# A change to a kernel

A Trainium2 kernel in raw Bass. Each change is traced through the code before it is run; then its result is given, and at the end why.

## The inputs

From the reference program:

~~~python
kernel_name = 'mk_metaformer_d1_conv_nhwc128_r2_3d5edc'
_drawn_inputs = setup_inputs
def setup_inputs(seed: int=0):
    np.random.seed(seed)
    _w = jnp.asarray
    def _rec_inputs():
        import jax
        import jax.numpy as jnp
        _gk = jax.random.key(seed)
        x = -0.0003972 + 0.9999 * jax.random.normal(jax.random.fold_in(_gk, 1), (1, 160, 160, 64), jnp.float32)
        return x
    x = _rec_inputs()
    def _L0_conv_setup():
        import jax, jax.numpy as jnp
        import numpy as np
        B, N, D, H, DH = (1, 160, 64, 4, 32)
        INNER = H * DH
        key = jax.random.key(seed)
        ks = jax.random.split(key, 7)
        sd = D ** (-0.5)
        return {'pairwise_repr': jax.random.normal(ks[0], (B, N, N, D), dtype=jnp.float32), 'mask': jnp.ones((B, N), dtype=bool), 'Wq': jax.random.normal(ks[1], (D, INNER), dtype=jnp.float32) * sd, 'Wk': jax.random.normal(ks[2], (D, INNER), dtype=jnp.float32) * sd, 'Wv': jax.random.normal(ks[3], (D, INNER), dtype=jnp.float32) * sd, 'Wg': jax.random.normal(ks[4], (D, INNER), dtype=jnp.float32) * sd, 'Wo': jax.random.normal(ks[5], (INNER, D), dtype=jnp.float32) * INNER ** (-0.5), 'Wb': jax.random.normal(ks[6], (D, H), dtype=jnp.float32) * sd}
    _L0_conv_all = _L0_conv_setup()
    _L0_conv_in = {k: v for k, v in _L0_conv_all.items() if k in ('mask', 'Wq', 'Wk', 'Wv', 'Wg', 'Wo', 'Wb')}
    del _L0_conv_all
    def _L0_ffn_setup():
        import jax, jax.numpy as jnp
        import numpy as np
        B, N, D, C, E, K = (8, 4096, 64, 64, 8, 2)
        key = jax.random.key(seed)
        k0, k1, k2 = jax.random.split(key, 3)
        x = jax.random.normal(k0, (B, N, D), dtype=jnp.float32)
        router_w = jax.random.normal(k1, (D, E), dtype=jnp.float32) * 0.05
        router_b = jnp.zeros((E,), dtype=jnp.float32)
        expert_w = jax.random.normal(k2, (E, D, C), dtype=jnp.float32) * (1.0 / np.sqrt(D))
        expert_b = jnp.zeros((E, C), dtype=jnp.float32)
        return {'x': x, 'router_w': router_w, 'router_b': router_b, 'expert_w': expert_w, 'expert_b': expert_b}
    _L0_ffn_all = _L0_ffn_setup()
    _L0_ffn_in = {k: v for k, v in _L0_ffn_all.items() if k in ('router_w', 'router_b', 'expert_w', 'expert_b')}
    del _L0_ffn_all
    return {'x': x, 'L0_conv_mask': _L0_conv_in['mask'], 'L0_conv_Wq': _L0_conv_in['Wq'], 'L0_conv_Wk': _L0_conv_in['Wk'], 'L0_conv_Wv': _L0_conv_in['Wv'], 'L0_conv_Wg': _L0_conv_in['Wg'], 'L0_conv_Wo': _L0_conv_in['Wo'], 'L0_conv_Wb': _L0_conv_in['Wb'], 'L0_ffn_router_w': _L0_ffn_in['router_w'], 'L0_ffn_router_b': _L0_ffn_in['router_b'], 'L0_ffn_expert_w': _L0_ffn_in['expert_w'], 'L0_ffn_expert_b': _L0_ffn_in['expert_b']}
def setup_inputs(seed=0):
    import zlib
    import numpy as np
    out = dict(_drawn_inputs(seed))
    spreads = {'L0_ffn_router_b': (0.0, 0.1), 'L0_ffn_expert_b': (0.0, 0.1)}
    factors = {}
    for name, (base, spread) in spreads.items():
        noise = np.random.default_rng([zlib.crc32(name.encode()), seed]).standard_normal(out[name].shape)
        drawn = base * np.exp(spread * noise) if base else spread * noise
        out[name] = jnp.asarray(drawn.astype(out[name].dtype))
    for name, factor in factors.items():
        out[name] = (out[name] * factor).astype(out[name].dtype)
    return out
~~~

## The kernel

This version passes the check below. Parts that the changes do not touch are left out, as marked.

~~~python
from contextlib import ExitStack
import concourse.bass as bass
from concourse import mybir
ALU = mybir.AluOpType
ACT = mybir.ActivationFunctionType
AX = mybir.AxisListType
F32 = mybir.dt.float32
F16 = mybir.dt.float16
P = 128
N = 160
D = 64
H = 4
DH = 32
E = 8
RG = 4
TG = RG * N
T = TG // P
GROUPS = N // RG
REST = N - P
CH = TG // 2
NT = H + 1
UP = 16.0
SCALE = DH ** -0.5
EPS1, EPS2 = 1e-6, 1e-5
FAR = 1e30
ROOT_D = float(D) ** 0.5
def need(eng, sem, value):
    if isinstance(value, int) and value <= 0:
        return
    eng.wait_ge(sem, value)
def build(nc, x, WqT, WkT, Wv, Wg, Wo, Wb, router_w, router_b, expert_w, expert_b, mask, out):
    with ExitStack() as ctx:
        def sb(name, shape, dt=F32):
            return ctx.enter_context(nc.sbuf_tensor(name, shape, dt))
        def sem(name):
            return ctx.enter_context(nc.semaphore(name))
        ps_scores = [[ctx.enter_context(nc.psum_tensor(f"ps_scores{a}{b}", [P, 512], F32))
                      for b in range(2)] for a in range(2)]
        ps_y = ctx.enter_context(nc.psum_tensor("ps_y", [P, 512], F32))
        ps_pt = ctx.enter_context(nc.psum_tensor("ps_pt", [P, 512], F32))
        ps_o = ctx.enter_context(nc.psum_tensor("ps_o", [P, 512], F32))
        ps_m = ctx.enter_context(nc.psum_tensor("ps_m", [P, 512], F32))
        ps_m16 = ps_m[:].bitcast(F16)
# ... lines 44 to 47 left out
        eps1, eps2 = sb("eps1", [P, T]), sb("eps2", [P, T])
        order = sb("order", [P, T, E])
# ... lines 50 to 57 left out
        rb = sb("rb", [P, T, E])
# ... lines 59 to 78 left out
        xs_mask = [sb(f"xs_mask{a}", [P, TG], F16) for a in range(2)]
        b_stage = [sb(f"b_stage{a}", [P, N]) for a in range(2)]
        xs = [sb(f"xs{a}", [P, TG], F16) for a in range(2)]
        y_hi = [sb(f"y_hi{c}", [P, H, CH], F16) for c in range(2)]
        y_lo = [sb(f"y_lo{c}", [P, H, CH], F16) for c in range(2)]
        v_main = [sb(f"v_main{a}", [P, RG, P]) for a in range(2)]
# ... lines 85 to 91 stand in the diff
        pn_main = [sb(f"pn_main{a}", [P, H, P]) for a in range(2)]
        pn_rest = [sb(f"pn_rest{a}", [P, H, REST]) for a in range(2)]
# ... lines 94 to 96 left out
        og = sb("og", [P, TG])
# ... lines 98 to 100 left out
        xs2 = sb("xs2", [P, T, P], F16)
        lg = sb("lg", [P, T, E])
        rt = sb("rt", [P, 8, T, E])
        rs = sb("rs", [P, 12, T])
        coef = sb("coef", [P, T, E])
        c_stack = sb("c_stack", [P, P], F16)
        c_t = sb("c_t", [P, P], F16)
# ... lines 108 to 115 left out
        wprep, gprod_done, w_ready = sem("wprep"), sem("gprod_done"), sem("w_ready")
        x_loaded = [sem(f"x_loaded{a}") for a in range(2)]
        sq_done, sq2_done = sem("sq_done"), sem("sq2_done")
        lnA, lnP, lnS, hi_ready, lo_ready = sem("lnA"), sem("lnP"), sem("lnS"), sem("hi_ready"), sem("lo_ready")
        t1_done, xs_made, b_done, b_evac = sem("t1_done"), sem("xs_made"), sem("b_done"), sem("b_evac")
        xs_kept = [sem(f"xs_kept{a}") for a in range(2)]
        b_written = [sem(f"b_written{a}") for a in range(2)]
# ... lines 123 to 129 stand in the diff
        g_done, g_evac = sem("g_done"), sem("g_evac")
        av_done, og_done, ogh_done, ogl_done = sem("av_done"), sem("og_done"), sem("ogh_done"), sem("ogl_done")
        wo_done, x1_done = sem("wo_done"), sem("x1_done")
        ln2A, ln2P, ln2S, hi2_ready, lo2_ready = sem("ln2A"), sem("ln2P"), sem("ln2S"), sem("hi2_ready"), sem("lo2_ready")
        t2_done, xs2_done = sem("t2_done"), sem("xs2_done")
        rt_done, lg_done, rt_step, rt_exp = sem("rt_done"), sem("lg_done"), sem("rt_step"), sem("rt_exp")
        c_ready, ct_done, ct_evac = sem("c_ready"), sem("ct_done"), sem("ct_evac")
        e_done, prod_done, mix_step, cb_done, yall_done, res_done = (
            sem("e_done"), sem("prod_done"), sem("mix_step"), sem("cb_done"), sem("yall_done"), sem("res_done"))
        res_stored = [sem(f"res_stored{a}") for a in range(2)]
        x_flat = x.rearrange("a r j d -> (a r j d)")
        out_flat = out.rearrange("a r j d -> (a r j d)")
        b_flat = b_dram.rearrange("r h j -> (r h j)")
        tokens = lambda flat, start: flat[bass.ds(start, TG * D)].rearrange("(p t d) -> p t d", p=P, t=T)
# ... lines 144 to 151 stand in the diff
            step(1, 1, 1, 1, 0)
            pairs_loop(eng, lambda n, a: step(n, a, 1, 1, 1), 2, GROUPS)
# ... lines 154 to 166 stand in the diff
            ld = lambda dst, src: sp.dma_start(dst, src).then_inc(w_loaded, 16)
            for half_ in range(2):
# ... lines 169 to 171 left out
                ld(w_raw[rows, X0:X0 + 512].rearrange("p (e c) -> p e c", e=E), expert_w.rearrange("e d c -> d e c"))
# ... lines 173 to 244 left out
        def _(pool):
# ... lines 246 to 262 left out
            def ln_scale(g, a, sums, step, eps, own):
# ... lines 264 to 274 left out
            def norm_main(g, r):
                a = r % 2
                pool.wait_ge(rinv_done, 4 * g + r + 1)
                need(pool, beta_done, 4 * g + r - 1)
                pool.tensor_tensor(pn_main[a][:], probs[a][:, 0:H, 0:P],
                                   rinv[a][:, 0:H].unsqueeze(2).broadcast_to([P, H, P]), ALU.mult).then_inc(pnm_done, 1)
            def og_low(g, r):
                pool.wait_ge(ogh_done, 4 * g + r + 1)
                pool.tensor_tensor(og_lo[:, N * r:N * r + N], og[:, N * r:N * r + N], og_hi[:, N * r:N * r + N],
                                   ALU.subtract).then_inc(ogl_done, 1)
            def mix(g, t):
                a, b = t % 2, 15 * g + 3 * t
                pool.wait_ge(prod_done, 5 * g + t + 1)
                pool.tensor_tensor(add1[a][:], prod[a][:, 0:4, :], prod[a][:, 4:8, :], ALU.add).then_inc(mix_step, 1)
                pool.wait_ge(mix_step, b + 1)
                pool.tensor_tensor(add2[a][:], add1[a][:, 0:2, :], add1[a][:, 2:4, :], ALU.add).then_inc(mix_step, 1)
                pool.wait_ge(mix_step, b + 2)
                if t == 0:
# ... lines 293 to 313 stand in the diff
            def square(g, a, src_done, sums, own):
                act.wait_ge(src_done, 3 * g + 3)
                need(act, sums, g - 1)
                act.activation(sq[a][:], xc[a][:], ACT.Square).then_inc(own, 1)
            def high(g, a, scaled, transposed, before, own):
                act.wait_ge(scaled, 3 * g + 3)
                need(act, transposed, before)
                act.activation(hl[a][:, :, 0, :], xn[a][:], ACT.Copy, scale=ROOT_D).then_inc(own, 1)
            def make_xs(g, a):
# ... lines 323 to 325 left out
                act.activation(xs[a][:].rearrange("c (p t) -> c t p", t=T),
                               ps_m16[:, 0:TG].rearrange("c (t p) -> c t p", t=T), ACT.Copy).then_inc(xs_made, 1)
            def phase1(n, a, g0, g1, g2):
                if g0: square(n, a, lnA, lnS, sq_done)
                if g2: make_xs(n - 2, a)
                if g1: high(n - 1, 1 - a, lnP, t1_done, n - 2, hi_ready)
# ... lines 332 to 343 stand in the diff
                act.wait_ge(alpha_done, q + 1)
                need(act, av_done, q - 1)
                act.activation(pt_main[a][:, :, 0:P], ps_pt[:].rearrange("j (h i) -> j h i", h=H),
                               ACT.Copy).then_inc(ptm_done, 1)
            def pt_beta(n, r):
                q, a = 4 * n + r, r % 2
                act.wait_ge(beta_done, q + 1)
                act.activation(pt_main[a][:, :, P:N], ps_o[:, N:N + P].rearrange("j (h i) -> j h i", h=H),
                               ACT.Copy).then_inc(ptb_done, 1)
                act.activation(pt_pack[a][:, 0:P], ps_o[:, N + P:N + 2 * P], ACT.Copy).then_inc(ptb_done, 1)
# ... lines 354 to 360 stand in the diff
                act.activation(og_hi[:, N * r:N * r + N], og[:, N * r:N * r + N], ACT.Copy).then_inc(ogh_done, 1)
            def keep_v(n, a):
                act.wait_ge(v_done, n + 1)
                need(act, av_done, 4 * (n - 1))
                act.activation(v_main[a][:], ps_m[:].rearrange("j (r e) -> j r e", r=RG), ACT.Copy,
                               scale=1.0 / UP).then_inc(v_evac, 1)
            def tanh_gate(n, a, c):
                act.wait_ge(g_done, 2 * n + c + 1)
# ... lines 369 to 421 stand in the diff
        @KE.vector
        def _(dve):
            made = [0]
            def prep(ins):
                ins.then_inc(wprep, 1)
# ... lines 427 to 466 left out
            def sum_squares(g, a, squared, scaled, own):
                dve.wait_ge(squared, g + 1)
                need(dve, scaled, 3 * (g - 1))
                dve.tensor_reduce(ln_s[a][:, 2, :], sq[a][:], AX.X, ALU.add).then_inc(own, 1)
            def low(g, a, high_done, own):
                dve.wait_ge(high_done, g + 1)
                dve.scalar_tensor_tensor(out=hl[a][:, :, 1, :], in0=xn[a][:], scalar=ROOT_D, in1=hl[a][:, :, 0, :],
                                         op0=ALU.mult, op1=ALU.subtract).then_inc(own, 1)
            def phase1(n, a, g0, g1, g2):
                if g2: low(n - 2, a, hi_ready, lo_ready)
                if g1: sum_squares(n - 1, 1 - a, sq_done, lnP, lnS)
                if g0:
                    dve.wait_ge(x_loaded[a], 8 * n + 16 - 8 * a)
                    center(n, a, xin, lnA, sq_done, lnP)
# ... lines 481 to 487 stand in the diff
            dve.tensor_tensor(bias_lo[:], bias32[:], bias_hi[:], ALU.subtract).then_inc(b_ready, 1)
            def row_max(n, r, u):
                a, k0, k1 = r % 2, (0, 3)[u], (3, NT)[u]
                i = 8 * n + 2 * r + u
                dve.wait_ge(s_done, i + 1)
# ... lines 493 to 500 stand in the diff
                need(dve, pnm_done, q - 1)
# ... lines 502 to 517 stand in the diff
                dve.wait_ge(g_evac, 2 * n + 2)
                need(dve, ogl_done, q - 3)
                dve.scalar_tensor_tensor(out=og[:, N * r:N * r + N], in0=gate[a][:, N * r:N * r + N], scalar=1.0,
                                         in1=ps_o[:, 0:N], op0=ALU.add, op1=ALU.mult).then_inc(og_done, 1)
            def keep_v_rest(n, a):
                dve.wait_ge(vr_done, n + 1)
                need(dve, av_done, 4 * (n - 1))
                dve.tensor_tensor(v_bd[a][:],
                                  ps_m[:, 0:RG * DH].rearrange("j (r e) -> j r e", r=RG).unsqueeze(2).broadcast_to([P, RG, H, DH]),
                                  headmask[:].unsqueeze(1).unsqueeze(3).broadcast_to([P, RG, H, DH]),
                                  ALU.mult).then_inc(vr_evac, 1)
            def attention_out(g, a):
                dve.wait_ge(wo_done, g + 1)
                dve.wait_ge(x_loaded[a], 8 * GROUPS + 8 * g + 16 - 8 * a)
                need(dve, res_done, g - 1)
                dve.scalar_tensor_tensor(out=x1[a][:], in0=ps_m[:, 0:T * D].rearrange("p (t d) -> p t d", t=T),
                                         scalar=0.5 / UP, in1=xin[a][:], op0=ALU.mult, op1=ALU.add).then_inc(x1_done, 1)
# ... lines 535 to 577 stand in the diff
                                  coef[:, t, :].unsqueeze(2).broadcast_to([P, E, D]), ALU.mult).then_inc(prod_done, 1)
            def finish(g, a):
                dve.wait_ge(cb_done, g + 1)
                dve.wait_ge(mix_step, 15 * g + 15)
                dve.tensor_tensor(yall[:], ps_m[:, 0:T * D].rearrange("p (t d) -> p t d", t=T), ymix[:], ALU.add).then_inc(yall_done, 1)
                dve.wait_ge(yall_done, g + 1)
                need(dve, res_stored[a], 8 * g - 8 * a)
# ... lines 585 to 629 stand in the diff
        @KE.tensor
        def _(pe):
# ... lines 632 to 658 left out
            def y_of(g, c, h, a):
# ... lines 660 to 666 left out
            def scores(n, r, u, a):
# ... lines 668 to 670 left out
                full, part = xs[a][:, N * r:N * r + N], xs_mask[a][:, N * r:N * r + N]
# ... lines 672 to 686 left out
            def alpha(n, r):
                q, a = 4 * n + r, r % 2
                pe.wait_ge(pnm_done, q + 1)
                need(pe, ptm_done, q)
                for h in range(H):
                    last = pe.transpose(ps_pt[:, P * h:P * h + P], pn_main[a][:, h, :], ident[:])
                last.then_inc(alpha_done, 1)
# ... lines 694 to 707 stand in the diff
                pe.wait_ge(v_evac, n + 1)
                pe.wait_ge(vr_evac, n + 1)
                need(pe, og_done, q)
                for h in range(H):
# ... lines 712 to 728 stand in the diff
                        o = ps_m[32 * h:32 * h + 32, DH * r:DH * r + DH]
                        mm(o, lhsT=cols, rhs=w_hi[:, V0 + DH * h:V0 + DH * h + DH], start=True, stop=False)
# ... lines 731 to 760 stand in the diff
                    mm(o, lhsT=og_hi[:, t:TG:T], rhs=w_hi[:, O0:O0 + D], start=True, stop=False)
# ... lines 762 to 833 stand in the diff
            run_steps(pe, step)
# ... lines 835 to 854 left out
~~~

## The check

Each version is built for the chip and then run in the instruction-level simulator with its race detector on. The run must end, and the outputs must be finite and agree with the reference within bounds. A version can fail by a data race, a semaphore race, a deadlock, NaN or inf, wrong values, a read of memory that it has not written, or a refusal by the build. The simulator fills memory that was never written with NaN and refuses most reads of bytes that still belong to an earlier tile.

## Change 1, to the kernel above

~~~diff
--- before.py
+++ after.py
@@ -85,7 +85,6 @@
         v_bd = [sb(f"v_bd{a}", [P, RG, H, DH]) for a in range(2)]
         gate = [sb(f"gate{a}", [P, TG]) for a in range(2)]
         negmax = [sb(f"negmax{a}", [P, NT]) for a in range(2)]
-        nbias = [sb(f"nbias{a}", [P, NT]) for a in range(2)]
         psum_row = [sb(f"psum_row{a}", [P, NT]) for a in range(2)]
         rinv = [sb(f"rinv{a}", [P, NT]) for a in range(2)]
         probs = [sb(f"probs{a}", [P, NT, N]) for a in range(2)]
@@ -123,7 +122,7 @@
         b_loaded, b_ready = sem("b_loaded"), sem("b_ready")
         xs_loaded = [sem(f"xs_loaded{a}") for a in range(2)]
         y_done, yhi_done, ylo_done = sem("y_done"), sem("yhi_done"), sem("ylo_done")
-        s_done, max_done, nb_done, exp_done = sem("s_done"), sem("max_done"), sem("nb_done"), sem("exp_done")
+        s_done, max_done, exp_done = sem("s_done"), sem("max_done"), sem("exp_done")
         rinv_done, pnm_done, pnr_done, tr_done = sem("rinv_done"), sem("pnm_done"), sem("pnr_done"), sem("tr_done")
         alpha_done, beta_done, ptm_done, ptb_done = sem("alpha_done"), sem("beta_done"), sem("ptm_done"), sem("ptb_done")
         v_done, v_evac, vr_done, vr_evac = sem("v_done"), sem("v_evac"), sem("vr_done"), sem("vr_evac")
@@ -144,8 +143,8 @@
         KE = ctx.enter_context(nc.Block())
         def pairs_loop(eng, body, first, end):
             with eng.Fori(0, (end - first) // 2) as i:
-                body(i * 2 + first, 0)
-                body(i * 2 + (first + 1), 1)
+                body(i * 2 + first, first % 2)
+                body(i * 2 + (first + 1), 1 - first % 2)
         N_CONST = 16 + 1 + 2
         def run_phase1(eng, step):
             step(0, 0, 1, 0, 0)
@@ -154,13 +153,16 @@
             step(GROUPS, 0, 0, 1, 1)
             step(GROUPS + 1, 1, 0, 0, 1)
         def run_steps(eng, step):
-            step(0, 0, (1, 0, 0, 1))
-            step(1, 1, (1, 1, 0, 1))
-            pairs_loop(eng, lambda n, a: step(n, a, (1, 1, 1, 1)), 2, GROUPS - 2)
-            step(GROUPS - 2, 0, (1, 1, 1, 1))
-            step(GROUPS - 1, 1, (1, 1, 1, 0))
-            step(GROUPS, 0, (0, 1, 1, 0))
-            step(GROUPS + 1, 1, (0, 0, 1, 0))
+            step(0, 0, (1, 0, 0, 0, 1))
+            step(1, 1, (1, 1, 0, 0, 1))
+            step(2, 0, (1, 1, 1, 0, 1))
+            pairs_loop(eng, lambda n, a: step(n, a, (1, 1, 1, 1, 1)), 3, GROUPS - 1)
+            step(GROUPS - 1, 1, (1, 1, 1, 1, 0))
+            step(GROUPS, 0, (0, 1, 1, 1, 0))
+            step(GROUPS + 1, 1, (0, 0, 1, 1, 0))
+            step(GROUPS + 2, 0, (0, 0, 0, 1, 0))
+        def back(n, r, k, do):
+            return (n, r - k, do[0]) if r >= k else (n - 1, r - k + RG, do[1])
         N_WLOAD = 2 * 5 + 3 + T + 3 * T + 1
         @KE.sync
         def _(sp):
@@ -293,21 +295,17 @@
                     need(pool, yall_done, g)
                 pool.tensor_tensor(ymix[:, t, :], add2[a][:, 0, :], add2[a][:, 1, :], ALU.add).then_inc(mix_step, 1)
             def step(n, a, do):
-                att, wo, ex, _ = do
-                if wo: norm_main(n - 1, 3)
-                if wo: og_low(n - 1, 2)
-                if att: norm_main(n, 0)
-                if wo: og_low(n - 1, 3)
-                if att: norm_main(n, 1)
-                if ex: mix(n - 2, 0)
-                if ex: mix(n - 2, 1)
-                if att: og_low(n, 0)
-                if att: norm_main(n, 2)
-                if ex: mix(n - 2, 2)
-                if ex: mix(n - 2, 3)
-                if ex: mix(n - 2, 4)
-                if wo: ln_scale(n - 1, (a + 1) % 2, ln2S, lo2_ready, eps2, ln2P)
-                if att: og_low(n, 1)
+                att, wo, ex, fin, _ = do
+                for r in range(RG):
+                    if wo: og_low(n - 1, r)
+                    g1, r1, on = back(n, r, 1, do)
+                    if on: norm_main(g1, r1)
+                    if r == 0 and ex: ln_scale(n - 2, a, ln2S, lo2_ready, eps2, ln2P)
+                    if r == 0 and fin: mix(n - 3, 0)
+                    if r == 1 and fin: mix(n - 3, 1)
+                    if r == 1 and fin: mix(n - 3, 2)
+                    if r == 2 and fin: mix(n - 3, 3)
+                    if r == 2 and fin: mix(n - 3, 4)
             run_steps(pool, step)
         @KE.scalar
         def _(act):
@@ -332,12 +330,12 @@
             run_phase1(act, phase1)
             def exp(n, r, u):
                 a, k0, k1 = r % 2, (0, 3)[u], (3, NT)[u]
-                act.wait_ge(nb_done, 8 * n + 2 * r + u + 1)
+                act.wait_ge(max_done, 8 * n + 2 * r + u + 1)
                 need(act, pnm_done, 4 * n + r - 1)
                 need(act, pnr_done, 2 * (4 * n + r - 1))
                 for k in range(k0, k1):
                     e = act.activation(probs[a][:, k, :], ps_scores[a][u][:, (k - k0) * N:(k - k0 + 1) * N], ACT.Exp,
-                                       bias=nbias[a][:, k:k + 1], scale=1.0 / UP, accum_out=psum_row[a][:, k:k + 1])
+                                       bias=negmax[a][:, k:k + 1], accum_out=psum_row[a][:, k:k + 1])
                 e.then_inc(exp_done, 1)
             def pt_alpha(n, r):
                 q, a = 4 * n + r, r % 2
@@ -354,7 +352,7 @@
             def y_high(g, c, h):
                 act.wait_ge(y_done, 8 * g + 4 * c + h + 1)
                 need(act, s_done, 8 * (g - 1) + 4 * (c + 1))
-                act.activation(y_hi[c][:, h, :], ps_y[:, 0:CH], ACT.Copy).then_inc(yhi_done, 1)
+                act.activation(y_hi[c][:, h, :], ps_y[:, 0:CH], ACT.Copy, scale=1.0 / UP).then_inc(yhi_done, 1)
             def og_high(n, r):
                 act.wait_ge(og_done, 4 * n + r + 1)
                 need(act, wo_done, n)
@@ -369,53 +367,43 @@
                 need(act, og_done, 4 * (n - 1))
                 act.activation(gate[a][:, CH * c:CH * c + CH], ps_m[:, 0:CH], ACT.Tanh,
                                scale=0.5 / UP).then_inc(g_evac, 1)
+            def keep_xs2(g):
+                act.wait_ge(t2_done, g + 1)
+                need(act, e_done, 5 * g)
+                act.activation(xs2[:], ps_m16[:, 0:TG].rearrange("c (t p) -> c t p", t=T), ACT.Copy).then_inc(xs2_done, 1)
+            def router_exp(g):
+                act.wait_ge(rt_step, 21 * g + 12)
+                act.activation(rs[:, 5, :], rs[:, 4, :], ACT.Exp, scale=1.0 / UP).then_inc(rt_exp, 1)
+            def keep_coef(g):
+                act.wait_ge(ct_done, g + 1)
+                act.activation(c_t[:], ps_m16[:, 0:P], ACT.Copy).then_inc(ct_evac, 1)
             def step(n, a, do):
-                att, wo, ex, more = do
-                b = 1 - a
-                if att: keep_v(n, a)
-                if att: exp(n, 0, 0)
-                if att: exp(n, 0, 1)
-                if wo: pt_alpha(n - 1, 3)
-                if att: y_high(n, 1, 0)
-                if wo: pt_beta(n - 1, 3)
-                if att: tanh_gate(n, a, 0)
-                if ex: high(n - 2, a, ln2P, t2_done, n - 2, hi2_ready)
-                if wo: og_high(n - 1, 2)
-                if att: y_high(n, 1, 1)
-                if att: tanh_gate(n, a, 1)
-                if ex:
-                    act.wait_ge(t2_done, n - 1)
-                    if not isinstance(n, int) or n > 2:
-                        act.wait_ge(e_done, 5 * (n - 2))
-                    act.activation(xs2[:], ps_m16[:, 0:TG].rearrange("c (t p) -> c t p", t=T), ACT.Copy).then_inc(xs2_done, 1)
-                if att: exp(n, 1, 0)
-                if att: exp(n, 1, 1)
-                if att: pt_alpha(n, 0)
-                if att: y_high(n, 1, 2)
-                if att: pt_beta(n, 0)
-                if wo: og_high(n - 1, 3)
-                if att: y_high(n, 1, 3)
-                if att: exp(n, 2, 0)
-                if att: exp(n, 2, 1)
-                if att: pt_alpha(n, 1)
-                if more: y_high(n + 1, 0, 0)
-                if att: pt_beta(n, 1)
-                if ex:
-                    act.wait_ge(rt_step, 21 * (n - 2) + 12)
-                    act.activation(rs[:, 5, :], rs[:, 4, :], ACT.Exp, scale=1.0 / UP).then_inc(rt_exp, 1)
-                if att: og_high(n, 0)
-                if more: y_high(n + 1, 0, 1)
-                if ex:
-                    act.wait_ge(ct_done, n - 1)
-                    act.activation(c_t[:], ps_m16[:, 0:P], ACT.Copy).then_inc(ct_evac, 1)
-                if att: exp(n, 3, 0)
-                if wo: square(n - 1, b, ln2A, ln2S, sq2_done)
-                if att: exp(n, 3, 1)
-                if att: pt_alpha(n, 2)
-                if more: y_high(n + 1, 0, 2)
-                if att: pt_beta(n, 2)
-                if att: og_high(n, 1)
-                if more: y_high(n + 1, 0, 3)
+                att, wo, ex, fin, more = do
+                for r in range(RG):
+                    g1, r1, on1 = back(n, r, 1, do)
+                    g2, r2, on2 = back(n, r, 2, do)
+                    g3, r3, on3 = back(n, r, 3, do)
+                    if on1: exp(g1, r1, 1)
+                    if r == 0 and att: keep_v(n, a)
+                    if r == 0 and ex: square(n - 2, a, ln2A, ln2S, sq2_done)
+                    if r == 2 and fin: keep_coef(n - 3)
+                    if r == 0 and att: y_high(n, 1, 0)
+                    if r == 1 and att: y_high(n, 1, 3)
+                    if r == 2 and more: y_high(n + 1, 0, 1)
+                    if att: exp(n, r, 0)
+                    if r == 2 and ex: keep_xs2(n - 2)
+                    if on2: pt_alpha(g2, r2)
+                    if r == 0 and att: y_high(n, 1, 1)
+                    if r == 2 and more: y_high(n + 1, 0, 2)
+                    if on2: pt_beta(g2, r2)
+                    if r == 0 and att: tanh_gate(n, a, 0)
+                    if r == 1 and ex: high(n - 2, a, ln2P, t2_done, n - 2, hi2_ready)
+                    if r == 0 and att: y_high(n, 1, 2)
+                    if r == 1 and more: y_high(n + 1, 0, 0)
+                    if r == 2 and more: y_high(n + 1, 0, 3)
+                    if on3: og_high(g3, r3)
+                    if r == 0 and att: tanh_gate(n, a, 1)
+                    if r == 3 and ex: router_exp(n - 2)
             for h in range(H):
                 y_high(0, 0, h)
             run_steps(act, step)
@@ -481,7 +469,7 @@
                 if g2:
                     dve.wait_ge(b_done, n - 1)
                     need(dve, b_written[a], 8 * (n - 2) - 8 * a)
-                    dve.tensor_copy(b_stage[a][:], ps_y[:, 0:N]).then_inc(b_evac, 1)
+                    dve.tensor_scalar(b_stage[a][:], ps_y[:, 0:N], 1.0 / UP, None, ALU.mult).then_inc(b_evac, 1)
             run_phase1(dve, phase1)
             dve.wait_ge(b_loaded, 16 * 5)
             prep(dve.tensor_copy(bias_hi[:], bias32[:]))
@@ -493,8 +481,6 @@
                 dve.tensor_reduce(negmax[a][:, k0:k1],
                                   ps_scores[a][u][:, 0:(k1 - k0) * N].rearrange("i (k j) -> i k j", j=N),
                                   AX.X, ALU.max, negate=True).then_inc(max_done, 1)
-                dve.wait_ge(max_done, i + 1)
-                dve.tensor_scalar(nbias[a][:, k0:k1], negmax[a][:, k0:k1], 1.0 / UP, None, ALU.mult).then_inc(nb_done, 1)
             def norm_rest(n, r):
                 q, a = 4 * n + r, r % 2
                 dve.wait_ge(exp_done, 2 * q + 2)
@@ -502,16 +488,20 @@
                 dve.reciprocal(rinv[a][:], psum_row[a][:]).then_inc(rinv_done, 1)
                 dve.wait_ge(rinv_done, q + 1)
                 need(dve, beta_done, q - 1)
+                need(dve, tr_done, q - 1)
                 dve.tensor_scalar(pn_pack[a][:], probs[a][:, H, :], rinv[a][:, H:NT], None, ALU.mult).then_inc(pnr_done, 1)
                 dve.tensor_tensor(pn_rest[a][:], probs[a][:, 0:H, P:N],
                                   rinv[a][:, 0:H].unsqueeze(2).broadcast_to([P, H, REST]), ALU.mult).then_inc(pnr_done, 1)
+            def turn_rest(n, r):
+                q, a = 4 * n + r, r % 2
                 dve.wait_ge(pnr_done, 2 * q + 1)
                 need(dve, av_done, q - 1)
                 dve.transpose(pt_pack[a][:, P:N], pn_pack[a][:, P:N]).then_inc(tr_done, 1)
             def y_low(g, c, h):
                 i = 8 * g + 4 * c + h
                 dve.wait_ge(yhi_done, i + 1)
-                dve.tensor_tensor(y_lo[c][0:D, h, :], ps_y[0:D, 0:CH], y_hi[c][0:D, h, :], ALU.subtract).then_inc(ylo_done, 1)
+                dve.scalar_tensor_tensor(out=y_lo[c][0:D, h, :], in0=ps_y[0:D, 0:CH], scalar=1.0 / UP,
+                                         in1=y_hi[c][0:D, h, :], op0=ALU.mult, op1=ALU.subtract).then_inc(ylo_done, 1)
             def gated(n, r, a):
                 q = 4 * n + r
                 dve.wait_ge(av_done, q + 1)
@@ -535,43 +525,48 @@
                 dve.wait_ge(x1_done, g + 1)
                 center(g, a, x1, ln2A, sq2_done, ln2P)
             wide = lambda v: v.unsqueeze(2).broadcast_to([P, T, E])
-            def route(g, part):
-                def then(ins, k):
-                    ins.then_inc(rt_step, 1)
-                    dve.wait_ge(rt_step, 21 * g + k)
+            def route(g, steps):
                 L, tt, red = lg[:], dve.tensor_tensor, dve.tensor_reduce
-                if part == 0:
-                    dve.wait_ge(rt_done, g + 1)
-                    tt(L, ps_m[:, 0:T * E].rearrange("p (t e) -> p t e", t=T), rb[:], ALU.add).then_inc(lg_done, 1)
-                    dve.wait_ge(lg_done, g + 1)
-                    then(red(rs[:, 0, :], L, AX.X, ALU.max), 1)
-                    then(tt(rt[:, 0], L, wide(rs[:, 0, :]), ALU.is_equal), 2)
-                    then(tt(rt[:, 1], rt[:, 0], order[:], ALU.mult), 3)
-                    then(red(rs[:, 1, :], rt[:, 1], AX.X, ALU.max), 4)
-                    then(tt(rt[:, 2], rt[:, 1], wide(rs[:, 1, :]), ALU.is_equal), 5)
-                if part == 1:
-                    then(dve.scalar_tensor_tensor(out=rt[:, 3], in0=rt[:, 2], scalar=-FAR, in1=L, op0=ALU.mult, op1=ALU.add), 6)
-                    then(red(rs[:, 2, :], rt[:, 3], AX.X, ALU.max), 7)
-                    then(tt(rt[:, 4], rt[:, 3], wide(rs[:, 2, :]), ALU.is_equal), 8)
-                    then(tt(rt[:, 5], rt[:, 4], order[:], ALU.mult), 9)
-                    then(red(rs[:, 3, :], rt[:, 5], AX.X, ALU.max), 10)
-                    then(tt(rt[:, 6], rt[:, 5], wide(rs[:, 3, :]), ALU.is_equal), 11)
-                    then(tt(rs[:, 4, :], rs[:, 2, :], rs[:, 0, :], ALU.subtract), 12)
-                if part == 2:
-                    dve.wait_ge(rt_exp, g + 1)
-                    then(dve.tensor_scalar(rs[:, 6, :], rs[:, 5, :], 1.0, None, ALU.add), 13)
-                    then(dve.reciprocal(rs[:, 7, :], rs[:, 6, :]), 14)
-                    then(tt(rs[:, 8, :], rs[:, 5, :], rs[:, 7, :], ALU.mult), 15)
-                    then(tt(rt[:, 7], rt[:, 2], wide(rs[:, 7, :]), ALU.mult), 16)
-                    then(tt(rt[:, 0], rt[:, 6], wide(rs[:, 8, :]), ALU.mult), 17)
-                    then(tt(coef[:], rt[:, 7], rt[:, 0], ALU.add), 18)
-                    flat = coef[:].rearrange("p t e -> p (t e)")
-                    then(dve.tensor_copy(c_stack[:, 0:40], flat), 19)
-                    then(tt(c_stack[:, 40:80], flat, c_stack[:, 0:40], ALU.subtract), 20)
-                    then(dve.tensor_copy(c_stack[:, 80:120], c_stack[:, 0:40]), 21)
+                flat = coef[:].rearrange("p t e -> p (t e)")
+                for k in steps:
+                    if k == 0:
+                        dve.wait_ge(rt_done, g + 1)
+                        tt(L, ps_m[:, 0:T * E].rearrange("p (t e) -> p t e", t=T), rb[:], ALU.add).then_inc(lg_done, 1)
+                        continue
+                    if k == 1:
+                        dve.wait_ge(lg_done, g + 1)
+                    else:
+                        dve.wait_ge(rt_step, 21 * g + k - 1)
+                    if k == 13:
+                        dve.wait_ge(rt_exp, g + 1)
+                    if k == 1: i = red(rs[:, 0, :], L, AX.X, ALU.max)
+                    if k == 2: i = tt(rt[:, 0], L, wide(rs[:, 0, :]), ALU.is_equal)
+                    if k == 3: i = tt(rt[:, 1], rt[:, 0], order[:], ALU.mult)
+                    if k == 4: i = red(rs[:, 1, :], rt[:, 1], AX.X, ALU.max)
+                    if k == 5: i = tt(rt[:, 2], rt[:, 1], wide(rs[:, 1, :]), ALU.is_equal)
+                    if k == 6: i = dve.scalar_tensor_tensor(out=rt[:, 3], in0=rt[:, 2], scalar=-FAR, in1=L,
+                                                            op0=ALU.mult, op1=ALU.add)
+                    if k == 7: i = red(rs[:, 2, :], rt[:, 3], AX.X, ALU.max)
+                    if k == 8: i = tt(rt[:, 4], rt[:, 3], wide(rs[:, 2, :]), ALU.is_equal)
+                    if k == 9: i = tt(rt[:, 5], rt[:, 4], order[:], ALU.mult)
+                    if k == 10: i = red(rs[:, 3, :], rt[:, 5], AX.X, ALU.max)
+                    if k == 11: i = tt(rt[:, 6], rt[:, 5], wide(rs[:, 3, :]), ALU.is_equal)
+                    if k == 12: i = tt(rs[:, 4, :], rs[:, 2, :], rs[:, 0, :], ALU.subtract)
+                    if k == 13: i = dve.tensor_scalar(rs[:, 6, :], rs[:, 5, :], 1.0, None, ALU.add)
+                    if k == 14: i = dve.reciprocal(rs[:, 7, :], rs[:, 6, :])
+                    if k == 15: i = tt(rs[:, 8, :], rs[:, 5, :], rs[:, 7, :], ALU.mult)
+                    if k == 16: i = tt(rt[:, 7], rt[:, 2], wide(rs[:, 7, :]), ALU.mult)
+                    if k == 17: i = tt(rt[:, 0], rt[:, 6], wide(rs[:, 8, :]), ALU.mult)
+                    if k == 18: i = tt(coef[:], rt[:, 7], rt[:, 0], ALU.add)
+                    if k == 19: i = dve.tensor_copy(c_stack[:, 0:40], flat)
+                    if k == 20: i = tt(c_stack[:, 40:80], flat, c_stack[:, 0:40], ALU.subtract)
+                    if k == 21: i = dve.tensor_copy(c_stack[:, 80:120], c_stack[:, 0:40])
+                    i.then_inc(rt_step, 1)
             def weigh(g, t):
                 a = t % 2
                 dve.wait_ge(e_done, 5 * g + t + 1)
+                if t == 0:
+                    dve.wait_ge(rt_step, 21 * g + 18)
                 if t >= 2:
                     dve.wait_ge(mix_step, 15 * g + 3 * (t - 2) + 1)
                 dve.tensor_tensor(prod[a][:], ps_m[:].rearrange("p (e c) -> p e c", e=E),
@@ -585,45 +580,41 @@
                 dve.scalar_tensor_tensor(out=res[a][:], in0=yall[:], scalar=1.0 / UP, in1=x1[a][:],
                                          op0=ALU.mult, op1=ALU.add).then_inc(res_done, 1)
             def step(n, a, do):
-                att, wo, ex, more = do
+                att, wo, ex, fin, more = do
                 b = 1 - a
-                if att: row_max(n, 0, 0)
-                if att: row_max(n, 0, 1)
-                if att: keep_v_rest(n, a)
-                if att: y_low(n, 1, 0)
-                if ex: low(n - 2, a, hi2_ready, lo2_ready)
-                if wo: gated(n - 1, 2, b)
-                if att: y_low(n, 1, 1)
-                if att: norm_rest(n, 0)
-                if att: row_max(n, 1, 0)
-                if att: row_max(n, 1, 1)
-                if att: y_low(n, 1, 2)
-                if ex: route(n - 2, 0)
-                if wo: gated(n - 1, 3, b)
-                if att: y_low(n, 1, 3)
-                if att: norm_rest(n, 1)
-                if att: row_max(n, 2, 0)
-                if ex: route(n - 2, 1)
-                if att: row_max(n, 2, 1)
-                if wo: attention_out(n - 1, b)
-                if more: y_low(n + 1, 0, 0)
-                if ex: route(n - 2, 2)
-                if ex: weigh(n - 2, 0)
-                if att: gated(n, 0, a)
-                if more: y_low(n + 1, 0, 1)
-                if ex: weigh(n - 2, 1)
-                if att: norm_rest(n, 2)
-                if att: row_max(n, 3, 0)
-                if att: row_max(n, 3, 1)
-                if ex: weigh(n - 2, 2)
-                if wo: sum_squares(n - 1, b, sq2_done, ln2P, ln2S)
-                if more: y_low(n + 1, 0, 2)
-                if ex: weigh(n - 2, 3)
-                if att: gated(n, 1, a)
-                if more: y_low(n + 1, 0, 3)
-                if ex: weigh(n - 2, 4)
-                if att: norm_rest(n, 3)
-                if ex: finish(n - 2, a)
+                for r in range(RG):
+                    g1, r1, on1 = back(n, r, 1, do)
+                    g2, r2, on2 = back(n, r, 2, do)
+                    g3, r3, on3 = back(n, r, 3, do)
+                    if att: row_max(n, r, 0)
+                    if r == 1 and fin: weigh(n - 3, 1)
+                    if r == 3 and ex: route(n - 2, range(1, 4))
+                    if on1: norm_rest(g1, r1)
+                    if r == 0 and ex: sum_squares(n - 2, a, sq2_done, ln2P, ln2S)
+                    if on2: turn_rest(g2, r2)
+                    if r == 0 and att: y_low(n, 1, 0)
+                    if r == 1 and att: y_low(n, 1, 3)
+                    if r == 2 and more: y_low(n + 1, 0, 1)
+                    if r == 3 and ex: route(n - 2, range(4, 7))
+                    if att: row_max(n, r, 1)
+                    if r == 0 and att: keep_v_rest(n, a)
+                    if r == 1 and fin: weigh(n - 3, 2)
+                    if r == 3 and ex: route(n - 2, range(7, 9))
+                    if r == 3 and wo: attention_out(n - 1, b)
+                    if r == 3 and ex: route(n - 2, range(9, 13))
+                    if r == 0 and att: y_low(n, 1, 1)
+                    if r == 2 and more: y_low(n + 1, 0, 2)
+                    if r == 1 and fin: weigh(n - 3, 3)
+                    if r == 1 and ex: low(n - 2, a, hi2_ready, lo2_ready)
+                    if r == 2 and fin: finish(n - 3, b)
+                    if on3: gated(g3, r3, a if r == 3 else b)
+                    if r == 0 and att: y_low(n, 1, 2)
+                    if r == 1 and more: y_low(n + 1, 0, 0)
+                    if r == 2 and more: y_low(n + 1, 0, 3)
+                    if r == 1 and fin: weigh(n - 3, 4)
+                    if r == 2 and ex: route(n - 2, range(0, 1))
+                    if r == 3 and ex: route(n - 2, range(13, 22))
+                    if r == 3 and ex: weigh(n - 2, 0)
             for h in range(H):
                 y_low(0, 0, h)
             run_steps(dve, step)
@@ -694,14 +685,15 @@
             def beta(n, r):
                 q, a = 4 * n + r, r % 2
                 pe.wait_ge(pnr_done, 2 * q + 2)
+                need(pe, ptb_done, 2 * q)
                 need(pe, og_done, q - 1)
                 pe.transpose(ps_o[:, N:N + P], pn_pack[a][:, 0:P], ident[:])
                 pe.transpose(ps_o[:, N + P:N + 2 * P], pn_rest[a][:].rearrange("i h j -> i (h j)"), ident[:]).then_inc(beta_done, 1)
-            def attend(n, r, a):
+            def attend(n, r, a, more_beta):
                 q, b = 4 * n + r, r % 2
                 pe.wait_ge(ptm_done, q + 1)
                 pe.wait_ge(tr_done, q + 1)
-                if more_beta[0]:
+                if more_beta:
                     pe.wait_ge(ptb_done, 2 * q + 4)
                 else:
                     pe.wait_ge(ptb_done, 2 * q + 2)
@@ -712,17 +704,20 @@
                     mm(ps_o[32 * h:32 * h + 32, 0:N], lhsT=v_main[a][:, r, 32 * h:32 * h + 32], rhs=pt_main[b][:, h, :],
                        start=True, stop=False)
                 mm(ps_o[:, 0:N], lhsT=v_bd[a][:, r].rearrange("j h e -> j (h e)"), rhs=pt_pack[b][:], start=False, stop=True).then_inc(av_done, 1)
-            more_beta = [True]
+            reader = [None, 0]
+            def take_m(sem_, value):
+                if reader[0] is not None:
+                    need(pe, *reader)
+                reader[:] = sem_, value
             def project_v(n, a):
-                need(pe, x1_done, n - 1)
-                need(pe, yall_done, n - 2)
+                take_m(v_evac, n + 1)
                 for r in range(RG):
                     cols = xs[a][:, N * r:N * r + P]
                     mm(ps_m[:, P * r:P * r + P], lhsT=cols, rhs=w_hi[:, V0:V0 + P], start=True, stop=False)
                     last = mm(ps_m[:, P * r:P * r + P], lhsT=cols, rhs=w_lo[:, V0:V0 + P], start=False, stop=True)
                 last.then_inc(v_done, 1)
             def project_v_rest(n, a):
-                pe.wait_ge(v_evac, n + 1)
+                take_m(vr_evac, n + 1)
                 for r in range(RG):
                     cols = xs[a][:, N * r + P:N * r + N]
                     for h in range(H):
@@ -731,30 +726,22 @@
                         last = mm(o, lhsT=cols, rhs=w_lo[:, V0 + DH * h:V0 + DH * h + DH], start=False, stop=True)
                 last.then_inc(vr_done, 1)
             def project_gate(n, a, c):
-                if c == 0:
-                    pe.wait_ge(vr_evac, n + 1)
-                else:
-                    pe.wait_ge(g_evac, 2 * n + 1)
+                take_m(g_evac, 2 * n + c + 1)
                 cols = xs[a][:, CH * c:CH * c + CH]
                 mm(ps_m[:, 0:CH], lhsT=w_hi[:, G0:G0 + P], rhs=cols, start=True, stop=False)
                 mm(ps_m[:, 0:CH], lhsT=w_lo[:, G0:G0 + P], rhs=cols, start=False, stop=True).then_inc(g_done, 1)
-            def turn2(g, a, att):
-                if att:
-                    pe.wait_ge(g_evac, 2 * (g + 2) + 2)
-                need(pe, yall_done, g)
-                need(pe, x1_done, g + 1)
+            def turn2(g, a):
+                take_m(xs2_done, g + 1)
                 turn(g, a, lo2_ready, t2_done)
             def router(g):
+                take_m(lg_done, g + 1)
                 pe.wait_ge(xs2_done, g + 1)
                 for t in range(T):
                     mm(ps_m[:, E * t:E * t + E], lhsT=xs2[:, t, :], rhs=w_hi[:, R0:R0 + E], start=True, stop=False)
                     last = mm(ps_m[:, E * t:E * t + E], lhsT=xs2[:, t, :], rhs=w_lo[:, R0:R0 + E], start=False, stop=True)
                 last.then_inc(rt_done, 1)
-            def project_out(g, att, ex):
-                if att:
-                    pe.wait_ge(g_evac, 2 * (g + 1) + 2)
-                if ex:
-                    pe.wait_ge(lg_done, g)
+            def project_out(g):
+                take_m(x1_done, g + 1)
                 pe.wait_ge(ogl_done, 4 * g + 4)
                 for t in range(T):
                     o = ps_m[:, D * t:D * t + D]
@@ -762,72 +749,56 @@
                     mm(o, lhsT=og_hi[:, t:TG:T], rhs=w_lo[:, O0:O0 + D], start=False, stop=False)
                     last = mm(o, lhsT=og_lo[:, t:TG:T], rhs=w_hi[:, O0:O0 + D], start=False, stop=True)
                 last.then_inc(wo_done, 1)
-            def experts(g, t, wo):
-                if t == 0:
-                    pe.wait_ge(lg_done, g + 1)
-                    if wo: pe.wait_ge(x1_done, g + 2)
-                elif t == 2:
-                    pe.wait_ge(ct_evac, g + 1)
-                else:
-                    pe.wait_ge(prod_done, 5 * g + t)
+            def experts(g, t):
+                take_m(prod_done, 5 * g + t + 1)
                 mm(ps_m[:], lhsT=xs2[:, t, :], rhs=w_hi[:, X0:X0 + 512], start=True, stop=False)
                 mm(ps_m[:], lhsT=xs2[:, t, :], rhs=w_lo[:, X0:X0 + 512], start=False, stop=True).then_inc(e_done, 1)
             def turn_coef(g):
-                pe.wait_ge(prod_done, 5 * g + 2)
+                take_m(ct_evac, g + 1)
                 pe.wait_ge(rt_step, 21 * g + 21)
                 pe.transpose(ps_m16[:, 0:P], c_stack[:], ident16[:]).then_inc(ct_done, 1)
             def expert_bias(g):
-                pe.wait_ge(prod_done, 5 * g + 5)
+                take_m(yall_done, g + 1)
+                pe.wait_ge(ct_evac, g + 1)
                 for t in range(T):
                     last = mm(ps_m[:, D * t:D * t + D], lhsT=c_t[:], rhs=eb_sel[:, t, :], start=True, stop=True)
                 last.then_inc(cb_done, 1)
             def step(n, a, do):
-                att, wo, ex, more = do
+                att, wo, ex, fin, more = do
                 b = 1 - a
-                if att: scores(n, 0, 0, a)
-                if att: project_v(n, a)
-                if att: scores(n, 0, 1, a)
-                if att: project_v_rest(n, a)
-                if wo: alpha(n - 1, 3)
-                if att: y_of(n, 1, 0, a)
-                if wo: beta(n - 1, 3)
-                if att: project_gate(n, a, 0)
-                if wo: attend(n - 1, 2, b)
-                if att: y_of(n, 1, 1, a)
-                if att: project_gate(n, a, 1)
-                if att: scores(n, 1, 0, a)
-                if ex: turn2(n - 2, a, att)
-                if att: scores(n, 1, 1, a)
-                if att: alpha(n, 0)
-                if att: y_of(n, 1, 2, a)
-                if att: beta(n, 0)
-                if ex: router(n - 2)
-                more_beta[0] = bool(att)
-                if wo: attend(n - 1, 3, b)
-                more_beta[0] = True
-                if att: y_of(n, 1, 3, a)
-                if att: scores(n, 2, 0, a)
-                if att: scores(n, 2, 1, a)
-                if wo: project_out(n - 1, att, ex)
-                if att: alpha(n, 1)
-                if more: y_of(n + 1, 0, 0, b)
-                if att: beta(n, 1)
-                if ex: experts(n - 2, 0, wo)
-                if att: attend(n, 0, a)
-                if more: y_of(n + 1, 0, 1, b)
-                if ex: experts(n - 2, 1, wo)
-                if att: scores(n, 3, 0, a)
-                if ex: turn_coef(n - 2)
-                if att: scores(n, 3, 1, a)
-                if ex: experts(n - 2, 2, wo)
-                if att: alpha(n, 2)
-                if more: y_of(n + 1, 0, 2, b)
-                if att: beta(n, 2)
-                if ex: experts(n - 2, 3, wo)
-                if att: attend(n, 1, a)
-                if more: y_of(n + 1, 0, 3, b)
-                if ex: experts(n - 2, 4, wo)
-                if ex: expert_bias(n - 2)
+                if not isinstance(n, int) or n >= 3: reader[:] = prod_done, 5 * (n - 3) + 1
+                elif n == 2: reader[:] = x1_done, n - 1
+                elif n == 1: reader[:] = g_evac, 2 * n
+                for r in range(RG):
+                    g2, r2, on2 = back(n, r, 2, do)
+                    g3, r3, on3 = back(n, r, 3, do)
+                    if att: scores(n, r, 0, a)
+                    if r == 0 and att: project_v(n, a)
+                    if r == 1 and fin: experts(n - 3, 1)
+                    if r == 2 and fin: turn_coef(n - 3)
+                    if r == 0 and att: y_of(n, 1, 0, a)
+                    if r == 1 and att: y_of(n, 1, 3, a)
+                    if r == 2 and more: y_of(n + 1, 0, 1, b)
+                    if att: scores(n, r, 1, a)
+                    if r == 0 and att: project_v_rest(n, a)
+                    if r == 1 and fin: experts(n - 3, 2)
+                    if r == 2 and ex: turn2(n - 2, a)
+                    if r == 3 and wo: project_out(n - 1)
+                    if on2: alpha(g2, r2)
+                    if r == 0 and att: y_of(n, 1, 1, a)
+                    if r == 2 and more: y_of(n + 1, 0, 2, b)
+                    if on2: beta(g2, r2)
+                    if r == 0 and att: project_gate(n, a, 0)
+                    if r == 1 and fin: experts(n - 3, 3)
+                    if r == 2 and fin: expert_bias(n - 3)
+                    if on3: attend(g3, r3, a if r == 3 else b, on2)
+                    if r == 0 and att: y_of(n, 1, 2, a)
+                    if r == 1 and more: y_of(n + 1, 0, 0, b)
+                    if r == 2 and more: y_of(n + 1, 0, 3, b)
+                    if r == 0 and att: project_gate(n, a, 1)
+                    if r == 1 and fin: experts(n - 3, 4)
+                    if r == 2 and ex: router(n - 2)
+                    if r == 3 and ex: experts(n - 2, 0)
             for h in range(H):
                 y_of(0, 0, h, 0)
             pe.wait_ge(b_ready, 1)
~~~

### Trace

1. Hunks in diff order.
 - `nbias` and `nb_done` go.
 - `pairs_loop` takes its parity from `first`. `run_steps` gains a `fin` flag, a loop from 3 to 38 and a step 42. `back` is new.
 - Pool `step` is reordered: `norm_main` one row late, `ln_scale` for n-2, `mix` for n-3.
 - ACT: `exp` waits `max_done` and uses `negmax` with no scale. `y_high` is scaled 1/UP. `keep_xs2`, `router_exp` and `keep_coef` are named, and the step is reordered.
 - DVE: `b_stage` and `y_lo` are scaled 1/UP. `turn_rest` is split off with a `tr_done` wait. `route` takes step lists. `weigh` waits `rt_step`, and the step is reordered.
 - PE: `beta` waits `ptb_done`. `attend` takes `more_beta`. PE: `take_m` orders every user of bank `ps_m` in the steps (phase 1 does not call it), and the step is reordered.

2. Loop bounds. With GROUPS = 40 the loop makes (39-3)//2 = 18 trips, n = 3..38. Parities are 1 then 0: n=3 odd, n=4 even, n=38 with 0. Phase 1 starts at 2 and keeps 0, 1. Steps 39 (1), 40 (0), 41 (1), 42 (0) match. `back(40,0,1)` gives (39,3,do[1]=1); `back(41,0,1)` gives do[1]=0. Every row of group 39 runs once.

3. Scaling. Do all terms of the scores lose the same factor? `y_hi` = ps_y/16, `y_lo` = ps_y/16 - y_hi, and the bias goes through `b_stage` at 1/16. `exp` drops 1/UP, and `negmax` is the negated maximum of the same unscaled scores. Sixteen is a power of two, so the high parts lose nothing in the normal range and the low part only a negligible tail. The mask term is left out, but the mask is all ones. Values agree.

4. Can `row_max` overwrite `negmax[a]` while `exp` of row q-2 reads it? The write follows `dve.wait_ge(s_done, i + 1)`. That scores bank was read by exp i-4, the same exp that reads this slice. The deciding wait inside `scores` is left out, but without it the bank itself would be overwritten, and the removed `nbias` write leaned on the same chain. `max_done` orders the new read. Order is 8n+2r+u on both engines: exp(n,r,1) is followed by exp(n,r+1,0).

5. Rest-row buffers. `norm_rest(q)` overwrites `pn_pack[a]`, last read by `beta(q-2)` and `turn_rest(q-2)`. `beta_done` ≥ q-1 and `tr_done` ≥ q-1 cover both, and turn_rest(q-2) is queued earlier. `pt_pack` and `pt_main` writes need `av_done` ≥ q-1, attend(q-2).

6. Bank `ps_o`. PE runs beta(q), attend(q-1), beta(q+1), attend(q). Beta(q) waits `ptb_done` 2q and `og_done` q-1, so pt_beta(q-1) and gated(q-2) have finished. Attend(q) waits 2q+4, pt_beta(q+1), and `og_done` q. Thus gated never overlaps an ACT read or a PE write. At n=40, r=2, `on2` is 0 and attend(39,3) waits 2q+2, which is reachable. The Trainium skill's PSUM page says two engines on one bank and quadrant collide; these waits separate them.

7. Bank `ps_m`. Does the reset of `reader` name the true previous user? n=1: previous is project_gate(0,1), g_evac 2 = 2n. n=2: project_out(0), x1_done 1. n=3: experts(0,0), prod_done 1. n=42: experts(39,0), prod_done 196 = 5·39+1. Within n: v, rest, gate0, gate1, experts 1-4 of n-3, turn_coef(n-3), turn2(n-2), expert_bias(n-3), router(n-2), project_out(n-1), experts(n-2,0). Each takes the reader of the one before. The chain holds with absent flags too.

8. Router and expert scratch. `c_stack` for n-2 is written after `rt_done`, and router(n-2) follows turn_coef(n-3) on PE; matmuls complete in program order by the TensorE page. `c_t` is rewritten after `ct_done`, behind expert_bias of the previous group. `xs2` waits `e_done` 5g, all five experts of g-1. `coef` is rewritten after finish(n-3), whose mix_step wait covers weigh(n-3,4), and weigh 0 waits step 18. `prod[0]` at weigh(n-2,0) follows finish(n-3), which waited mix_step 15g+15. Route steps each wait on their predecessor, including step 13 on `rt_exp`.

9. Attention output. `gated(n,0)` waits `ogl_done` 4n-3, og_low(n-1,0). `og_high(n,0)` waits `wo_done` n, and project_out(n-1) stands earlier in the same r=3 on PE. Gate[a] waits gated(n-2,3). `x1[b]` for n-1 is written after `res_done` n-1, whose finish(n-3) is at r=2.

10. Cycles, step n. r=0: gate1 needs tanh_gate 0, placed after pt_beta(n-1,2), whose beta precedes. og_high(n-1,1) needs gated(n-1,1), whose attend precedes gate1. r=1: experts(n-3,3) needs weigh 2, behind row_max(n,1,1), whose scores are earlier on PE. weigh 3 needs mix(n-3,1), after norm_main(n,0), fed by norm_rest at r=1. r=2: turn2 needs ct_evac, queued on ACT before exp(n,2,0). expert_bias needs keep_xs2, and finish needs mix 4. Router waits yall, and finish precedes route 0 on DVE. r=3: router_exp follows og_high(n,0), fed by gated(n,0), which precedes route step 13. No cycle among the four engines.

11. y order: PE, ACT and DVE each issue c=1 h=0,1,2,3, then next c=0 h=0,1,2,3. y_high(n+1,0,0) needs s_done 8n+4, scores(n,1,1), earlier on PE at r=1. Scores(n,2,0) needs y_low(n,1,3), at DVE r=1.

12. Sync queue. Its loads and stores are left out. finish(n-2) moved past y_of(n+2,0,0), and y_of(n+1,0,0) moved ahead of project_out(n-1). If the sync queue placed the store wait for finish(n-2) before that load, the kernel would hang. Nothing printed shows such an order.

13. Layer norm 2. square, sum_squares and ln_scale for n-2 run at r=0, high and low at r=1, turn2 at r=2, all with parity a. attention_out(n-1,b) writes at r=3. Parities and distances hold.

14. Forecast: a pass. The riskiest new access is the reuse of `ps_m` over step boundaries, closed by `reader[:] = prod_done, 5 * (n - 3) + 1`. What doubt remains is a hang through the unprinted sync order.

Verdict before the run: it passes the check (chance of passing: 77 in 100).

### Result

The version passed the check.

## Why change 1 passed

A near version failed with a data race:

~~~text
PsumBankConflict: PSUM bank conflict (core 0): PE WRITE(ps_o) and the earlier Activation READ(ps_o) both use PSUM bank 6, partitions 0-31, and nothing orders them: the earlier instruction is Activation instruction #150 and engine PE is only synchronized with Activation instructions through #148.
Prior Instruction I-943 : ACT Activation out=[dt.float32@pt_pack0_set:[[160, 128], [1, 128]]] in=[dt.float32@ps_o_set+288:[[512, 128], [1, 128]], 0, 1, 0] func=ActivationFunctionType.Copy  update:S[ptb_done]++1
[cut]
~~~

From that version to this one:

~~~diff
--- before.py
+++ after.py
@@ -686,4 +686,5 @@
                 q, a = 4 * n + r, r % 2
                 pe.wait_ge(pnr_done, 2 * q + 2)
+                need(pe, ptb_done, 2 * q)
                 need(pe, og_done, q - 1)
                 pe.transpose(ps_o[:, N:N + P], pn_pack[a][:, 0:P], ident[:])
~~~

The easiest place to break is bank `ps_o` at the first rows. PE now issues `beta(0, 0)` in trip r = 2 and `beta(0, 1)` in trip r = 3 of step 0. No `attend` lies between them, since `on3` is 0 at r = 2. From q = 2 on, `attend` of row q-2 precedes `beta` of row q and its `ptb_done` wait of 2(q-2)+4 = 2q covers `pt_beta` of row q-1. For q = 1 nothing else does: `alpha` waits `ptm_done` 1, signalled before `pt_beta`, and `pnm_done` 2, which like `pnr_done` 4 rests on exps queued earlier on ACT, and the `og_done` need is 0.

The added `need(pe, ptb_done, 2 * q)` waits for 2, both copies of row 0. The near version lacks only this line. Its message names an Activation READ of `ps_o_set+288`, which is N + P, writing `pt_pack0` and incrementing `ptb_done`: the second copy of `pt_beta`, even row, likely q = 0. The PE write is not named; likely it is a transpose of `beta(0, 1)`.

The deciding rule, from the message and the Trainium skill's PSUM page alike, is that two engines must not touch one bank and quadrant unordered.

On a chip. No chip run of this version is shown, and a pass in the simulator leaves that open.

The trace in hindsight. The forecast was right. Step 6 decided it with "Beta(q) waits `ptb_done` 2q", though it never isolated q = 1, the one row where `attend` gives no cover, and step 14 ranked `ps_m` as riskier. Step 9 is false in "written after `res_done` n-1": `attention_out` with g = n-1 needs g-1 = n-2, which `finish(n-3)` supplies. Step 12 rested on the left-out sync queue; the pass settles its hang doubt for the simulated run. Steps 4 and 11 leaned on unprinted waits in `scores`.

To carry over. When a software pipeline is deepened and a PSUM bank's guard sits in a later stage such as `attend`, check the first rows, where that stage has not yet run, for a wait that covers the bank's previous reader.
